# A change to a kernel

A Trainium2 kernel in raw Bass. Each change is traced through the code before it is run; then its result is given, and at the end why.

## The inputs

From the reference program:

~~~python
kernel_name = 'mk_cond_seq_d4_seqx_r4_241ec6'
~~~

The reference program's inputs, by name, type and shape:

~~~text
x: float32 [2, 1024, 288]
cond_1152: float32 [2, 288]
L0_cond_P: float32 [288, 64]
L0_cond_W: float32 [2016, 288]
L0_cond_b: float32 [2016]
L1_cond_w_adaln: float32 [288, 1728]
L1_cond_b_adaln: float32 [1728]
L1_cond_w_qkv: float32 [288, 864]
L1_cond_b_qkv: float32 [864]
L1_cond_w_proj: float32 [288, 288]
L1_cond_b_proj: float32 [288]
L1_cond_w_gate: float32 [288, 4]
L1_cond_w1: float32 [4, 288, 1152]
L1_cond_b1: float32 [4, 1152]
L1_cond_w2: float32 [4, 1152, 288]
L1_cond_b2: float32 [4, 288]
L2_cond_w_qkv: float32 [288, 864]
L2_cond_b_qkv: float32 [864]
L2_cond_w_proj: float32 [288, 288]
L2_cond_b_proj: float32 [288]
L2_cond_qn_g: float32 [18]
L2_cond_qn_b: float32 [18]
L2_cond_kn_g: float32 [18]
L2_cond_kn_b: float32 [18]
L2_cond_w1: float32 [288, 1152]
L2_cond_b1: float32 [1152]
L2_cond_w2: float32 [1152, 288]
L2_cond_b2: float32 [288]
L2_cond_w_ada: float32 [288, 1728]
L2_cond_b_ada: float32 [1728]
L3_cond_W_qkv: float32 [288, 864]
L3_cond_b_qkv: float32 [864]
L3_cond_W_proj: float32 [288, 288]
L3_cond_b_proj: float32 [288]
L3_cond_W_fc1: float32 [288, 1152]
L3_cond_b_fc1: float32 [1152]
L3_cond_W_fc2: float32 [1152, 288]
L3_cond_b_fc2: float32 [288]
L3_cond_W_ada: float32 [288, 1728]
L3_cond_b_ada: float32 [1728]
~~~

## The kernel

This version passes the check below. Parts that the changes do not touch are left out, as marked.

~~~python
from contextlib import ExitStack, contextmanager
from itertools import count
import concourse.bass as bass
from concourse import mybir
F32 = mybir.dt.float32
F32R = mybir.dt.float32r
ACT = mybir.ActivationFunctionType
ALU = mybir.AluOpType
AX = mybir.AxisListType.X
P = 128
NB, SEQ, C = 2, 1024, 288
TOK = NB * SEQ
TILES = TOK // P
TPB = SEQ // P
NH, HD = 16, 18
HP = 32
QUADS = NH // 4
NQ = NB * QUADS
CH = 512
CPB = SEQ // CH
TPC = CH // P
# ... lines 22 to 25 left out
KT = FF // P
NE = 4
RD = 64
SCALE = float(HD) ** -0.5
# ... lines 30 to 32 left out
SUMCOL = HD
@contextmanager
def signals(nc, tag):
    made = []
    def make(name):
        made.append(nc.alloc_semaphore(tag + name))
        return made[-1]
    yield make
    nc.clear_and_free_semaphores(made)
    nc.all_engine_barrier()
# ... lines 43 to 65 stand in the diff
            pool.wait_ge(made, 2)
            pool.affine_select(out=b, in_=b, compare_op=ALU.is_ge, fill=0.0,
                               base=HD - 1, pattern=[[HP, 4], [0, HP]], channel_multiplier=-1).then_inc(made, 1)
            pool.wait_ge(made, 3)
            pool.affine_select(out=b, in_=b, compare_op=ALU.is_ge, fill=0.0,
                               base=HD - 1, pattern=[[0, 4], [-1, HP]], channel_multiplier=0).then_inc(made, 1)
            pool.wait_ge(made, 4)
    center = ctx.enter_context(nc.sbuf_tensor("center", [P, P], F32))
    with nc.Block() as block:
# ... lines 75 to 81 stand in the diff
    gate_scr = nc.dram_tensor("gate_scr", (3, 2, P, NB, C), F32, kind="Internal").ap()
    rot = ctx.enter_context(nc.sbuf_tensor("rot", [RD, NB, RD], F32))
    k.update(fm=fm, gate_scr=gate_scr, rot=rot)
    with ExitStack() as ph:
        sb = lambda n, s, dt=F32: ph.enter_context(nc.sbuf_tensor("c_" + n, s, dt))
        sem = ph.enter_context(signals(nc, "c_"))
        condT = sb("condT", [96, 3, NB])
        sig = sb("sig", [96, 3, NB])
        rep = sb("rep", [96, 3, NB, P])
        wfm = sb("wfm", [96, 2, 3, 4 * CP])
# ... lines 92 to 101 left out
        small, silu_done, sig_done, rep_done = sem("small"), sem("silu"), sem("sig"), sem("rep")
        ada = [sem(f"ada{p}") for p in range(2)]
        rw = [sem(f"rw{p}") for p in range(2)]
        mm_f, mm_g, mm_v, got_f, got_g, got_v, sent = (
            sem("mm_f"), sem("mm_g"), sem("mm_v"), sem("got_f"), sem("got_g"), sem("got_v"), sem("sent"))
        block = ph.enter_context(nc.Block())
        @block.sync
        def _(sp):
# ... lines 110 to 122 left out
            for b in range(NB):
                sp.dma_start(rot[:, b, :], vrow[b:b + 1, :].rearrange("o (i j) -> o i j", i=RD)).then_inc(sent, 16)
            for l in range(3):
                sp.wait_ge(got_g, 4 * (l + 1))
                for g in range(2):
                    sp.dma_start(gate_scr[l, g], gates[l][:, g, :, :]).then_inc(sent, 16)
            sp.wait_ge(sent, 32 + 96)
# ... lines 130 to 141 left out
        def _(dve):
            dve.wait_ge(small, 16 * 9)
            dve.wait_ge(sig_done, 1)
            dve.tensor_tensor(silu[:, :, :], condT[:, :, :], sig[:, :, :], ALU.mult).then_inc(silu_done, 1)
            dve.wait_ge(silu_done, 1)
            dve.tensor_copy(rep[:, :, :, :], silu[:, :, :].unsqueeze(3).broadcast_to([96, 3, NB, P])).then_inc(rep_done, 1)
# ... lines 148 to 151 left out
            for l in range(3):
                dve.wait_ge(mm_f, l + 1)
                dve.tensor_tensor(fm[l][:, :, :, :], psf[:, l % 2, 0:FT * 4 * NB].rearrange("p (f m b) -> p f m b", f=FT, m=4),
                                  bfm[:, l, :, :].unsqueeze(3).broadcast_to([P, FT, 4, NB]), ALU.add).then_inc(got_f, 1)
# ... lines 156 to 194 left out
def rotate(nc, d, k, x):
    ident, rot = k["ident"], k["rot"]
    W = C
    with ExitStack() as ph:
        sb = lambda n, s, dt=F32: ph.enter_context(nc.sbuf_tensor("r_" + n, s, dt))
        sem = ph.enter_context(signals(nc, "r_"))
# ... lines 201 to 205 left out
        sc = sb("sc", [P, 16])
        xT = sb("xT", [96, 3, TOK])
        skew = sb("skew", [RD, 4, RD])
        ex = sb("ex", [RD, 2, 4, RD])
# ... lines 210 to 223 left out
        loaded, xloaded, dv, row, row2, sel_ok, nsq_ok, nrm_ok, upd, mm, dd, xo = (
            sem("loaded"), sem("xloaded"), sem("dve_self"), sem("row"), sem("row2"), sem("sel"), sem("nsq"), sem("nrm"),
# ... lines 226 to 234 left out
        def _(pool):
# ... lines 236 to 242 left out
            pool.affine_select(out=N1[:, 0, :], in_=A[0:RD, 0:RD], compare_op=ALU.is_gt, fill=0.0,
                               base=0, pattern=[[-1, RD]], channel_multiplier=1).then_inc(xo, 1)
# ... lines 245 to 424 left out
        sb = lambda n, s, dt=F32: ph.enter_context(nc.sbuf_tensor(tag + n, s, dt))
        self.k, self.x, self.which, self.l = k, x, which, l
# ... lines 427 to 482 left out
    def transpose(self, pe, i, c):
        pe.wait_ge(self.s_xn, i * CPB + c + 1)
        pe.wait_ge(self.s_y, i * CPB + c + 1)
        for f in range(FT):
            for t in range(TPC):
                r = pe.transpose(self.psT[:, f, t * P:(t + 1) * P], self.xn[:, c, t, f * P:(f + 1) * P], self.k["ident"][:, :])
        r.then_inc(self.s_T, 1)
def project_qkv(nc, d, k, l, x, qk_scr, v_scr):
    norm = l == 1
    RING = 2 if norm else 4
    NQK = 2 * QUADS
    NM, NV = CPB * NQK, CPB * TPC
    MM0 = NM + NV
    with ExitStack() as ph:
        tag = f"q{l}_"
        sb = lambda n, s, dt=F32: ph.enter_context(nc.sbuf_tensor(tag + n, s, dt))
        sem = ph.enter_context(signals(nc, tag))
# ... lines 500 to 530 left out
        sent = [sem(f"sent{n}") for n in range(4)]
        vsent = [sem(f"vsent{n}") for n in range(2)]
        block = ph.enter_context(nc.Block())
        use = lambda i, c, w: i * (NM + NV) + c * (NQK + TPC) + w
# ... lines 535 to 582 left out
        def _(act):
# ... lines 584 to 588 left out
            act.activation(W8[:, :], raw[:, 2, :], ACT.Copy).then_inc(w_h, 1)
            act.wait_ge(small, 48 if norm else 32)
            with act.Fori(0, NB) as i:
                prep.deviation(act, i)
                for c in range(CPB):
                    act.wait_ge(mm, use(i, c + 1, 0))
                    prep.high(act, i, c, XH[:, c, :, :], X8[:, c, :])
                for c in range(CPB):
                    for n in range(NQK if not norm else NQK + 3):
                        if not norm:
                            act.wait_ge(mm, use(i, c, TPC + n) + 1 + MM0)
# ... lines 600 to 608 left out
                        if 2 <= n <= NQK + 1:
# ... lines 610 to 612 left out
                            act.activation(sdev[:, :], psV[:, :], ACT.Sqrt, bias=k["eps"][:, 1:2]).then_inc(p_dev, 1)
                        if n >= 3:
# ... lines 615 to 618 left out
                            act.activation(hst[:, m % 4, :], qn[:, m % 2, :], ACT.Identity,
                                           bias=gb[:, w + 1:w + 2], scale=gb[:, w:w + 1]).then_inc(out_h, 1)
        @block.vector
        def _(dve):
            dve.sem_inc(prep.s_y, 1)
            dve.sem_inc(freed, RING)
            if norm:
                dve.sem_inc(out_l, 2)
                dve.sem_inc(p_rdev, 1)
                dve.sem_inc(p_qn, 2)
            dve.wait_ge(small, 48 if norm else 32)
            with dve.Fori(0, NB) as i:
# ... lines 631 to 633 left out
                for c in range(CPB):
                    for t in range(TPC):
                        dve.wait_ge(mm, use(i, c, t) + 1 + MM0)
                        dve.wait_ge(vsent[t % 2], (i * (NV // 2) + (c * TPC + t) // 2 + 1) * 16)
                        dve.tensor_tensor(vst[:, t % 2, :], ps[:, t % RING, :], bv[:, :], ALU.add).then_inc(freed, 1)
                    for n in range(NQK if not norm else NQK + 3):
                        if not norm:
                            dve.wait_ge(out_h, tile(i, c, n) + 3)
                            dve.wait_ge(mm, use(i, c, TPC + n) + 1 + MM0)
                            slot_free(dve, i, c, n)
                            dve.scalar_tensor_tensor(out=lst[:, n % 4, :], in0=ps[:, (TPC + n) % RING, :],
                                                     scalar=bqk[:, n:n + 1], in1=hst[:, n % 4, :].bitcast(F32),
                                                     op0=ALU.add, op1=ALU.subtract).then_inc(freed, 1)
                            continue
                        if n < NQK:
                            dve.wait_ge(mm, use(i, c, TPC + n) + 1 + MM0)
                            dve.wait_ge(p_cen, tile(i, c, n) + 1)
                            dve.tensor_scalar(praw[:, n % 2, :], ps[:, (TPC + n) % RING, :], bqk[:, n:n + 1], None,
                                              ALU.add).then_inc(freed, 1)
                        if 2 <= n <= NQK + 1:
                            g, m = tile(i, c, n - 2), n - 2
                            w = 2 * (m // QUADS)
                            dve.wait_ge(p_dev, g + 2)
                            dve.wait_ge(p_qn, g + 2)
                            dve.reciprocal(rdev[:, :], sdev[:, :]).then_inc(p_rdev, 1)
                            dve.wait_ge(p_rdev, g + 2)
                            dve.wait_ge(out_h, g + 1)
                            dve.tensor_tensor(qn[:, m % 2, :], psC[:, m % 2, :], rdev[:, :], ALU.mult).then_inc(p_qn, 1)
                            dve.wait_ge(p_qn, g + 3)
                            dve.wait_ge(out_l, g + 1)
                            dve.tensor_scalar(qy[:, m % 2, :], qn[:, m % 2, :], gb[:, w:w + 1], gb[:, w + 1:w + 2],
                                              ALU.mult, ALU.add).then_inc(p_y, 1)
                        if n >= 3:
# ... lines 667 to 670 left out
                            dve.tensor_tensor(lst[:, m % 4, :], qy[:, m % 2, :], hst[:, m % 4, :].bitcast(F32),
                                              ALU.subtract).then_inc(out_l, 1)
        @block.tensor
        def _(pe):
            pe.sem_inc(mm, MM0)
            if norm:
                pe.sem_inc(p_cen, 2)
                pe.sem_inc(p_var, 1)
            pe.wait_ge(w_h, 1)
            pe.wait_ge(w_l, 3)
            with pe.Fori(0, NB) as i:
                for c in range(CPB):
                    prep.transpose(pe, i, c)
                for c in range(CPB):
                    pe.wait_ge(prep.s_l, i * CPB + c + 1 + CPB)
                    pe.wait_ge(prep.s_h, i * CPB + c + 1)
                    for t in range(TPC):
                        pe.wait_ge(freed, use(i, c, t) + 1)
# ... lines 689 to 691 left out
                        terms.append((X8[:, c, cols], W8[:, vw]))
                        for a, (lhs, rhs) in enumerate(terms):
                            r = pe.matmul(ps[:, t % RING, :], lhs, rhs, start=(a == 0), stop=(a == 6))
                        r.then_inc(mm, 1)
                    for n in range(NQK if not norm else NQK + 2):
                        if n < NQK:
                            pe.wait_ge(freed, use(i, c, TPC + n) + 1)
                            cols = slice(n * P, (n + 1) * P)
                            terms = [(w_[:, f, cols], x_[:, c, f, :]) for x_, w_ in ((XH, WH), (XL, WH), (XH, WL)) for f in range(2)]
                            terms.append((W8[:, cols], X8[:, c, :]))
                            for a, (lhs, rhs) in enumerate(terms):
                                r = pe.matmul(ps[:, (TPC + n) % RING, :], lhs, rhs, start=(a == 0), stop=(a == 6))
                            r.then_inc(mm, 1)
                        if norm and 1 <= n <= NQK:
                            g = tile(i, c, n - 1)
                            pe.wait_ge(freed, use(i, c, TPC + n - 1) + 1 + RING)
                            pe.wait_ge(p_qn, g + 1)
                            pe.matmul(psC[:, (n - 1) % 2, :], k["center"][:, :], praw[:, (n - 1) % 2, :],
                                      start=True, stop=True).then_inc(p_cen, 1)
                        if norm and n >= 2:
                            g = tile(i, c, n - 2)
# ... lines 713 to 724 stand in the diff
        sem = ph.enter_context(signals(nc, tag))
        qd = [sb(f"qd{p}", [P, 4, SEQ], F32R) for p in range(2)]
        kd = [sb(f"kd{p}", [P, SEQ], F32R) for p in range(2)]
        qr = [sb(f"qr{p}", [P, 4, SEQ], F32R) for p in range(2)]
        kr = [sb(f"kr{p}", [P, 4, SEQ], F32R) for p in range(2)]
        vq = [sb(f"vq{p}", [P, TPB, P]) for p in range(2)]
        probs = [sb(f"probs{p}", [P, 4, CH]) for p in range(2)]
        mx = sb("mx", [P, 4 * TPB, 2])
        mm_ = sb("mm", [P, 4 * TPB])
# ... lines 734 to 746 stand in the diff
        m_in = [sem(f"m_in{p}") for p in range(2)]
        block = ph.enter_context(nc.Block())
        f = lambda ap: ap.bitcast(F32)
        def unit(scr, n):
# ... lines 751 to 760 stand in the diff
                kk = qk_scr[b % 2, 1, bass.ds(n, 1)].rearrange("o (h e) c -> e (o h) c", h=4)
                eng.dma_start(f(qr[p][HP * b:HP * b + HD, :, :]), q[0:HD]).then_inc(r_in[p], 16)
# ... lines 763 to 770 stand in the diff
                eng.dma_start(f(qr[p][row:row + 1, 2 * half:2 * half + 2, :]).rearrange("o h (t c) -> o (h t) c", c=P),
                              f(src[:, :])).then_inc(m_in[p], 16)
# ... lines 773 to 800 stand in the diff
                    load_v(sp, n + 2, p)
# ... lines 802 to 928 stand in the diff
        sb = lambda n, s, dt=F32: ph.enter_context(nc.sbuf_tensor(tag + n, s, dt))
        sem = ph.enter_context(signals(nc, tag))
        wp = sb("wp", [P, QUADS, C])
        bp = sb("bp", [P, C])
        gate = sb("gate", [P, NB, C])
        t = sb("t", [P, 2, C])
        t2 = sb("t2", [P, 2, C])
        ps = ph.enter_context(nc.psum_tensor(tag + "ps", [P, 4, CH], F32))
        w_in, mm, freed, biased, gated, added = (
            sem("w_in"), sem("mm"), sem("freed"), sem("biased"), sem("gated"), sem("added"))
        block = ph.enter_context(nc.Block())
        @block.sync
        def _(sp):
            sp.dma_start(wp[:, :, :], d[f"wp{l}"]).then_inc(w_in, 16)
            sp.dma_start(bp[:, :], d[f"bp{l}"].partition_broadcast(P)).then_inc(w_in, 16)
            sp.dma_start(gate[:, :, :], k["gate_scr"][l, 0]).then_inc(w_in, 16)
        @block.tensor
        def _(pe):
            pe.wait_ge(w_in, 48)
            for n in range(TILES):
# ... lines 949 to 955 stand in the diff
        def _(dve):
            dve.wait_ge(w_in, 48)
            for n in range(TILES):
                dve.wait_ge(mm, n + 1)
                if n >= 2:
                    dve.wait_ge(gated, n - 1)
                dve.tensor_tensor(t[:, n % 2, :], ps[:, n % 4, 0:C], bp[:, :], ALU.add).then_inc(freed, 1)
        @block.gpsimd
        def _(pool):
            pool.wait_ge(w_in, 48)
            for n in range(TILES):
# ... lines 967 to 969 left out
                pool.tensor_tensor(t2[:, n % 2, :], t[:, n % 2, :], gate[:, n // TPB, :], ALU.mult).then_inc(gated, 1)
                pool.wait_ge(gated, n + 1)
                pool.tensor_tensor(x[:, n, :], x[:, n, :], t2[:, n % 2, :], ALU.add).then_inc(added, 1)
def feed_forward(nc, d, k, l, x):
# ... lines 974 to 977 left out
    M = CHUNKS * KT
    DN0 = 2 * M
    with ExitStack() as outer:
        tag = f"f{l}_"
        osb = lambda n, s, dt=F32: outer.enter_context(nc.sbuf_tensor(tag + n, s, dt))
# ... lines 983 to 993 left out
        with ExitStack() as ph:
            sb = lambda n, s, dt=F32: ph.enter_context(nc.sbuf_tensor(tag + n, s, dt))
            sem = ph.enter_context(signals(nc, tag))
            prep = Prep(nc, ph, sem, k, l, 1, x, tag)
            if moe:
# ... lines 999 to 1003 left out
                psG = ph.enter_context(nc.psum_tensor(tag + "psG", [P, TPB, NE], F32))
                g_in, g_mm, g_got, g_dve, g_exp = sem("g_in"), sem("g_mm"), sem("g_got"), sem("g_dve"), sem("g_exp")
# ... lines 1006 to 1016 left out
            def stack(i, c):
                at = bass.ds(i * SEQ + c * CH, CH)
                return XH[:, :, at], XL[:, :, at], X8[:, at]
            @block.gpsimd
            def _(pool):
                pool.sem_inc(prep.s_l, CPB)
# ... lines 1023 to 1027 left out
            def _(act):
# ... lines 1029 to 1033 left out
                if moe:
                    act.wait_ge(g_dve, 2)
                    act.activation(ee[:, :, :], ee[:, :, :], ACT.Exp).then_inc(g_exp, 1)
            @block.vector
            def _(dve):
                dve.sem_inc(prep.s_y, 1)
                with dve.Fori(0, NB) as i:
# ... lines 1041 to 1043 left out
                    if moe:
                        dve.wait_ge(g_mm, i + 1)
                        dve.tensor_copy(lg[:, bass.ds(i * TPB, TPB), :], psG[:, :, :]).then_inc(g_got, 1)
                if moe:
                    done = count(1)
                    dve.wait_ge(g_got, NB)
                    dve.tensor_reduce(top[:, :], lg[:, :, :], AX, ALU.max).then_inc(g_dve, 1)
                    dve.wait_ge(g_dve, next(done))
                    dve.tensor_tensor(ee[:, :, :], lg[:, :, :], top[:, :].unsqueeze(2).broadcast_to([P, TILES, NE]), ALU.subtract).then_inc(g_dve, 1)
# ... lines 1053 to 1058 left out
                    dve.tensor_reduce(cw[:, :, :], cmp[:, :, :, :], AX, ALU.add).then_inc(g_dve, 1)
# ... lines 1060 to 1063 left out
                    dve.tensor_tensor(cw[:, :, :], cw[:, :, :], ee[:, :, :], ALU.mult).then_inc(g_dve, 1)
                    dve.wait_ge(g_dve, next(done))
                    dve.tensor_reduce(top[:, :], cw[:, :, :], AX, ALU.add).then_inc(g_dve, 1)
                    dve.wait_ge(g_dve, next(done))
                    dve.reciprocal(top[:, :], top[:, :]).then_inc(g_dve, 1)
                    dve.wait_ge(g_dve, next(done))
                    dve.tensor_tensor(cw[:, :, :], cw[:, :, :], top[:, :].unsqueeze(2).broadcast_to([P, TILES, NE]), ALU.mult).then_inc(g_dve, 1)
# ... lines 1071 to 1087 left out
        with ExitStack() as ph:
            sb = lambda n, s, dt=F32: ph.enter_context(nc.sbuf_tensor(tag + n, s, dt))
            sem = ph.enter_context(signals(nc, tag))
# ... lines 1091 to 1115 left out
            def _(sp):
                if moe:
                    with sp.Fori(1, NE) as e:
                        sp.wait_ge(split, e)
                        sp.dma_start(raw1[:, :, :], d[f"w1_{l}"][bass.ds(e, 1)].rearrange("o p f n -> p (o f) n")).then_inc(raw_in, 16)
                        sp.dma_start(raw2[:, :, :], d[f"w2_{l}"][bass.ds(e, 1)].rearrange("o p f n -> p (o f) n")).then_inc(raw_in, 16)
            @block.gpsimd
            def _(pool):
                def body(e, p):
                    pool.wait_ge(raw_in, 32 * (e + 1))
                    pool.wait_ge(dn, DN0 + M * (e - 1))
                    pool.wait_ge(b_in, 16 * (2 + n_exp))
                    pool.tensor_copy(b1e[p][:, :], b1[:, bass.ds(e, 1), :].rearrange("p o n -> p (o n)"))
                    pool.tensor_copy(W1H[p][:, :, :], raw1[:, 0:2, :])
                    pool.tensor_copy(W18[p][:, :], raw1[:, 2, :])
                    pool.tensor_copy(W2H[p][:, :, :], raw2[:, :, :]).then_inc(h_ok, 1)
                    pool.wait_ge(h_ok, 4 * e + 1)
                    pool.tensor_tensor(W1L[p][:, :, :], raw1[:, 0:2, :], W1H[p][:, :, :].bitcast(F32), ALU.subtract).then_inc(h_ok, 1)
                    for n, b in enumerate((1, 3)):
                        pool.wait_ge(h_ok, 4 * e + 2 + n)
                        rows = slice(32 * b, 32 * b + 32)
                        pool.tensor_tensor(W18[p][rows, :], raw1[rows, 2, :], W18[p][rows, :].bitcast(F32), ALU.subtract).then_inc(h_ok, 1)
                    pool.wait_ge(h_ok, 4 * e + 4)
                    pool.tensor_tensor(W2L[p][:, :, :], raw2[:, :, :], W2H[p][:, :, :].bitcast(F32), ALU.subtract).then_inc(split, 1)
                experts(pool, body)
            @block.scalar
            def _(act):
                act.sem_inc(acted, GS)
                def body(e, p):
                    act.wait_ge(split, e + 1)
                    for m in range(M):
                        g = M * e + m
                        act.wait_ge(up, g + 1)
                        act.wait_ge(dn, DN0 + g - GS + 1)
                        act.wait_ge(glow, g + 1)
                        bias = b1e[p][:, m % KT:m % KT + 1]
                        act.activation(gh[:, m % GS, :], psU[:, m % GS, :], func, bias=bias)
                        act.activation(g32[:, m % GS, :], psU[:, m % GS, :], func, bias=bias).then_inc(acted, 1)
                experts(act, body)
            @block.vector
            def _(dve):
                dve.sem_inc(glow, GS)
                dve.sem_inc(taken, TPC)
                dve.wait_ge(b_in, 16 * (2 + n_exp))
                per = (1 if moe else 0) + CHUNKS * TPC * 2
                def body(e, p):
                    before = e * per + (1 if moe else 0)
                    if moe:
                        dve.tensor_copy(cwe[:, :], cw[:, :, bass.ds(e, 1)].rearrange("p t o -> p (t o)")).then_inc(me, 1)
                    def take(c):
                        dve.wait_ge(dn, DN0 + M * e + KT * (c + 1))
                        for t in range(TPC):
                            dve.tensor_tensor(tb[:, t, :], psA[:, t, 0:C], b2[:, bass.ds(e, 1), :].rearrange("p o n -> p (o n)"),
                                              ALU.add).then_inc(taken, 1)
                    def add(c, t):
                        n = c * TPC + t
                        dve.wait_ge(taken, TPC + CHUNKS * TPC * e + TPC * c + t + 1)
                        if moe and n == 0:
                            dve.wait_ge(me, before)
                        dve.scalar_tensor_tensor(
                            out=tb[:, t, :], in0=tb[:, t, :], scalar=cwe[:, n:n + 1] if moe else 1.0,
                            in1=gate[:, n // TPB, :], op0=ALU.mult, op1=ALU.mult).then_inc(me, 1)
                        dve.wait_ge(me, before + 2 * n + 1)
                        dve.tensor_tensor(x[:, n, :], x[:, n, :], tb[:, t, :], ALU.add).then_inc(me, 1)
                        dve.wait_ge(me, before + 2 * n + 2)
                    for m in range(M + 2):
                        g = M * e + m
                        if m < M:
                            dve.wait_ge(acted, g + 1 + GS)
                            dve.wait_ge(dn, DN0 + g - GS + 1)
                            dve.tensor_tensor(gl[:, m % GS, :], g32[:, m % GS, :], gh[:, m % GS, :].bitcast(F32),
                                              ALU.subtract).then_inc(glow, 1)
                        c, r = divmod(m - 2 - (KT - 1), KT)
                        if c >= 0 and r == 0:
                            take(c)
                        if c >= 0 and 1 <= r <= TPC:
                            add(c, r - 1)
                    for t in range(TPC):
                        add(CHUNKS - 1, t)
                experts(dve, body)
            @block.tensor
            def _(pe):
                pe.sem_inc(dn, DN0)
                def down(e, p, m):
                    g, c, kt = M * e + m, m // KT, m % KT
                    pe.wait_ge(glow, g + 1 + GS)
                    for t in range(TPC):
                        if kt == 0:
                            pe.wait_ge(taken, CHUNKS * TPC * e + TPC * c + t + 1)
                        cols = slice(t * P, (t + 1) * P)
                        for a, (lhs, rhs) in enumerate(((gh, W2H), (gl, W2H), (gh, W2L))):
                            r = pe.matmul(psA[:, t, 0:C], lhs[:, m % GS, cols], rhs[p][:, kt, :],
                                          start=(kt == 0 and a == 0), stop=(kt == KT - 1 and a == 2))
                    r.then_inc(dn, 1)
                def body(e, p):
                    pe.wait_ge(split, e + 1)
                    for m in range(M + 2):
                        if m < M:
                            g, c, kt = M * e + m, m // KT, m % KT
                            cols = slice(kt * P, (kt + 1) * P)
                            at = slice(c * CH, (c + 1) * CH)
                            pe.wait_ge(acted, g + 1)
                            terms = [(w_[p][:, f, cols], x_[:, f, at]) for x_, w_ in ((XH, W1H), (XL, W1H), (XH, W1L)) for f in range(2)]
                            terms.append((W18[p][:, cols], X8[:, at]))
                            for a, (lhs, rhs) in enumerate(terms):
                                r = pe.matmul(psU[:, m % GS, :], lhs, rhs, start=(a == 0), stop=(a == 6))
                            r.then_inc(up, 1)
                        if m >= 2:
                            down(e, p, m - 2)
                experts(pe, body)
def build(nc, d, out):
    with ExitStack() as ctx:
        k = {}
        consts(nc, ctx, k)
        x = ctx.enter_context(nc.sbuf_tensor("x", [P, TILES, C], F32))
        qk_scr = nc.dram_tensor("qk_scr", (2, 2, NQ, P, SEQ), F32, kind="Internal").ap()
        v_scr = nc.dram_tensor("v_scr", (NQ, TPB, P, P), F32, kind="Internal").ap()
        condition(nc, ctx, d, k)
        rotate(nc, d, k, x)
# ... lines 1235 to 1241 stand in the diff
        stored = ctx.enter_context(nc.semaphore("stored"))
        with nc.Block() as block:
            @block.sync
            def _(sp):
                sp.dma_start(out.rearrange("b s c -> (b s) c").rearrange("(t p) c -> p t c", p=P), x[:, :, :]).then_inc(stored, 16)
                sp.wait_ge(stored, 16)
_OUT = ((NB, SEQ, C), "float32")
def _layout(a):
    import numpy as np
    z = lambda *s: np.zeros(s, np.float32)
# ... lines 1252 to 1255 left out
    def heads(w, one=None):
        p = z(*w.shape[:-1], NH, HP)
        p[..., :HD] = w.reshape(*w.shape[:-1], NH, HD)
        if one:
            p[..., SUMCOL] = 1.0
        return p.reshape(*w.shape[:-1], NH * HP)
# ... lines 1262 to 1280 left out
    for l, nm in enumerate(names):
# ... lines 1282 to 1290 left out
        d[f"bqk{l}"] = np.ascontiguousarray(np.concatenate([bq, bk]).reshape(2 * QUADS, P).T)
        d[f"bv{l}"] = heads(bqkv[2], True)
        wp = z(NH, HP, C)
        wp[:, :HD] = a[nm["p"]].reshape(NH, HD, C)
        d[f"wp{l}"] = np.ascontiguousarray(wp.reshape(QUADS, P, C).transpose(1, 0, 2))
# ... lines 1296 to 1304 left out
    g = z(4, 4, HP)
# ... lines 1306 to 1324 left out
~~~

## The check

Each version is built for the chip and then run in the instruction-level simulator with its race detector on. The run must end, and the outputs must be finite and agree with the reference within bounds. A version can fail by a data race, a semaphore race, a deadlock, NaN or inf, wrong values, a read of memory that it has not written, or a refusal by the build. The simulator fills memory that was never written with NaN and refuses most reads of bytes that still belong to an earlier tile. The race detector takes semaphore waits and drains, with what follows from them, as order. Queue order serves between TensorE's matmuls and transposes, except in the row-tile case below; on another engine it does not order a compute instruction's write after an earlier compute instruction's read, whatever the distance. It also counts as data races, when nothing orders them, two engines on one PSUM bank and 32-partition quadrant, reads included; two matmuls from different row tiles of one tiling mode into one bank and quadrant; and two Pool instructions in which different Q7 cores both read or both write the same 16 partitions, the cores being counted from each operand's start partition. A wait on an engine's compute instruction covers its earlier compute instructions. Most reads of SBUF or PSUM bytes last written under another tensor's name are refused, padding included.

## Change 1, to the kernel above

~~~diff
--- before.py
+++ after.py
@@ -43,23 +43,22 @@
 def consts(nc, ctx, out):
     ident = ctx.enter_context(nc.sbuf_tensor("ident", [P, P], F32))
     blocks = ctx.enter_context(nc.sbuf_tensor("blocks", [P, P], F32))
-    sumsel = ctx.enter_context(nc.sbuf_tensor("sumsel", [P, P], F32))
+    sumrow = ctx.enter_context(nc.sbuf_tensor("sumrow", [P, 4], F32))
     eps = ctx.enter_context(nc.sbuf_tensor("eps", [P, 2], F32))
     made = ctx.enter_context(nc.semaphore("const_made"))
     with nc.Block() as block:
         @block.gpsimd
         def _(pool):
             pool.memset(ident[:, :], 0.0)
-            pool.memset(sumsel[:, :], 0.0)
+            pool.memset(sumrow[:, :], 0.0)
             pool.memset(eps[:, 0:1], LN_EPS)
             pool.memset(eps[:, 1:2], QK_EPS)
             pool.memset(blocks[:, :], 1.0 / HD).then_inc(made, 1)
             pool.wait_ge(made, 1)
             pool.affine_select(out=ident[:, :], in_=ident[:, :], compare_op=ALU.not_equal, fill=1.0,
                                base=0, pattern=[[-1, P]], channel_multiplier=1)
-            v = sumsel[:, :].rearrange("p (a m) -> p a m", a=4)
-            pool.affine_select(out=v, in_=v, compare_op=ALU.not_equal, fill=1.0,
-                               base=-SUMCOL, pattern=[[-HP, 4], [0, HP]], channel_multiplier=1)
+            pool.affine_select(out=sumrow[:, :], in_=sumrow[:, :], compare_op=ALU.not_equal, fill=1.0,
+                               base=-SUMCOL, pattern=[[-HP, 4]], channel_multiplier=1)
             b = blocks[:, :].rearrange("p (a m) -> p a m", a=4)
             pool.affine_select(out=b, in_=b, compare_op=ALU.is_ge, fill=0.0,
                                base=0, pattern=[[-HP, 4], [0, HP]], channel_multiplier=1).then_inc(made, 1)
@@ -75,7 +74,7 @@
         @block.vector
         def _(dve):
             dve.tensor_tensor(center[:, :], ident[:, :], blocks[:, :], ALU.subtract)
-    out.update(ident=ident, blocks=blocks, sumsel=sumsel, eps=eps, center=center)
+    out.update(ident=ident, blocks=blocks, sumrow=sumrow, eps=eps, center=center)
 def condition(nc, ctx, d, k):
     silu = ctx.enter_context(nc.sbuf_tensor("siluT", [96, 3, NB], F32))
     fm = [ctx.enter_context(nc.sbuf_tensor(f"fm{l}", [P, FT, 4, NB], F32)) for l in range(3)]
@@ -713,12 +712,28 @@
                             pe.wait_ge(p_sq, g + 1)
                             pe.wait_ge(p_dev, g + 1)
                             pe.matmul(psV[:, :], k["blocks"][:, :], sq[:, :], start=True, stop=True).then_inc(p_var, 1)
+RING = 3
+EARLY = 18
+def ring_plan(find, ahead):
+    seq = []
+    if find:
+        seq += [("max", e) for e in range(EARLY, NMX)]
+        seq.insert(NMX // 2 + 4 - EARLY, ("turn", 0))
+        early = [("max2", e) for e in range(EARLY if ahead else 0)]
+        early.insert(4, ("turn", 1))
+        seq += early
+    steps = [seq[len(seq) * s // NS:len(seq) * (s + 1) // NS] for s in range(NS)]
+    for half, s in ((1, 1), (0, TPB + 1)):
+        steps[s].append(("sums", half))
+        steps[s + 1].append(("spread", half))
+    return steps
+NS = 2 * TPB
+NMX = 4 * TPB * 2
+WIDTH = lambda kind: 2 if kind == "turn" else 1
+UNIT_USES = NMX + 2 * 2 + 4
+FIRST_USES = NMX + 2 * 2 + EARLY
+assert UNIT_USES % RING == 0 and EARLY % RING == 0
 def attend(nc, d, k, l, qk_scr, v_scr, oT):
-    NS = 2 * TPB
-    NMX = 4 * TPB * 2
-    USES = NMX + 2
-    TURN = (40, USES - 1)
-    RING = 3
     with ExitStack() as ph:
         tag = f"a{l}_"
         sb = lambda n, s, dt=F32: ph.enter_context(nc.sbuf_tensor(tag + n, s, dt))
@@ -734,13 +749,13 @@
         mh = [sb(f"mh{p}", [2 * TPB, P], F32R) for p in range(2)]
         ml = [sb(f"ml{p}", [2 * TPB, P], F32R) for p in range(2)]
         u = sb("u", [P, CH])
-        rs = sb("rs", [P, CH])
+        inv = sb("inv", [P, TPC, 4])
         psS = ph.enter_context(nc.psum_tensor(tag + "psS", [P, 4, CH], F32))
         psO = ph.enter_context(nc.psum_tensor(tag + "psO", [P, CH], F32))
         psM = ph.enter_context(nc.psum_tensor(tag + "psM", [P, RING, CH], F32))
-        zeroed, mx_ready, mx_free, comb, mh_ok, sc, ex, pv, u_ok, bc, rec, o_ok = (
-            sem("zeroed"), sem("mx_ready"), sem("mx_free"), sem("comb"), sem("mh_ok"), sem("sc"),
-            sem("ex"), sem("pv"), sem("u_ok"), sem("bc"), sem("rec"), sem("o_ok"))
+        zero_d, zeroed, ring_ready, ring_free, comb, mh_ok, sc, ex, pv, u_ok, inv_ok, o_ok = (
+            sem("zero_d"), sem("zeroed"), sem("ring_ready"), sem("ring_free"), sem("comb"), sem("mh_ok"), sem("sc"),
+            sem("ex"), sem("pv"), sem("u_ok"), sem("inv_ok"), sem("o_ok"))
         d_in = [sem(f"d_in{p}") for p in range(2)]
         r_in = [sem(f"r_in{p}") for p in range(2)]
         v_in = [sem(f"v_in{p}") for p in range(2)]
@@ -751,10 +766,10 @@
             return scr[bass.ds(n, 1)].rearrange("o p c -> p (o c)")
         def load_d(eng, n, p):
             q, kk = qk_scr[0, 0], qk_scr[0, 1]
+            eng.dma_start(f(kd[p][:, :]), unit(kk, n)).then_inc(d_in[p], 16)
             for h in range(4):
                 r = slice(HP * h, HP * h + HD)
                 eng.dma_start(f(qd[p][r, h, :]), unit(q[:, r, :], n)).then_inc(d_in[p], 16)
-            eng.dma_start(f(kd[p][:, :]), unit(kk, n)).then_inc(d_in[p], 16)
         def load_r(eng, n, p):
             for b in range(4):
                 q = qk_scr[b // 2, 0, bass.ds(n, 1)].rearrange("o (h e) c -> e (o h) c", h=4)
@@ -763,8 +778,7 @@
                 eng.dma_start(f(kr[p][HP * b:HP * b + HD + 1, :, :]), kk[0:HD + 1]).then_inc(r_in[p], 16)
         def load_v(eng, n, p):
             eng.dma_start(vq[p][:, :, :], v_scr[bass.ds(n, 1)].rearrange("o t p c -> p (o t) c")).then_inc(v_in[p], 16)
-        def load_m(eng, n, p, half):
-            eng.wait_ge(mx_free, RING + USES * n + TURN[half] + 1)
+        def load_m(eng, p, half):
             for b in range(4):
                 src = (mh if b < 2 else ml)[half]
                 row = HP * b + HD
@@ -773,28 +787,53 @@
         def iterations(eng, body):
             with eng.Fori(0, NQ // 2 - 1) as i:
                 for p in range(2):
-                    body(i * 2 + p, i, p, True, True)
-            for p in range(2):
-                body(NQ - 2 + p, NQ // 2 - 1, p, False, p == 0)
+                    body(i * 2 + p, i, p, FIRST_USES + (i * 2 + p) * UNIT_USES, True, True)
+            start = FIRST_USES + (NQ - 2) * UNIT_USES
+            body(NQ - 2, NQ // 2 - 1, 0, start, True, False)
+            body(NQ - 1, NQ // 2 - 1, 1, start + UNIT_USES - EARLY, False, False)
+        def uses(find, ahead):
+            at, steps = 0, []
+            for step in ring_plan(find, ahead):
+                steps.append([])
+                for kind, e in step:
+                    steps[-1].append((kind, e, at, (FIRST_USES + at) % RING))
+                    at += WIDTH(kind)
+            return steps
+        first = [("max", e) for e in range(NMX)]
+        first.insert(NMX // 2 + 4, ("turn", 0))
+        first += [("max2", e) for e in range(EARLY)]
+        first.insert(NMX + 1 + 4, ("turn", 1))
+        opening, at = [], 0
+        for kind, e in first:
+            opening.append((kind, e, at, at % RING))
+            at += WIDTH(kind)
+        assert at == FIRST_USES
+        opening_turn = [a for kind, e, a, b in opening if kind == "turn"]
+        END = FIRST_USES + NQ * UNIT_USES - EARLY - (UNIT_USES - 4)
         @block.sync
         def _(sp):
+            sp.wait_ge(zero_d, 1)
+            load_d(sp, 0, 0)
             sp.wait_ge(zeroed, 1)
-            for p in range(2):
-                load_d(sp, p, p)
+            load_d(sp, 1, 1)
+            sp.wait_ge(zeroed, 3)
             load_r(sp, 0, 0)
             load_v(sp, 0, 0)
+            sp.wait_ge(zeroed, 5)
             load_r(sp, 1, 1)
             load_v(sp, 1, 1)
             for half in range(2):
-                load_m(sp, 0, 0, half)
-            def body(n, i, p, load, find):
-                if load:
-                    sp.wait_ge(mx_ready, USES * (n + 1))
+                sp.wait_ge(ring_free, RING + opening_turn[half] + 2)
+                load_m(sp, 0, half)
+            def body(n, i, p, start, find, ahead):
+                if ahead:
+                    sp.wait_ge(ring_ready, start)
                     load_d(sp, n + 2, p)
-                if find:
-                    for half in range(2):
-                        load_m(sp, n + 1, 1 - p, half)
-                if load:
+                turns = {e: a for step in uses(find, ahead) for kind, e, a, b in step if kind == "turn"}
+                for half in turns:
+                    sp.wait_ge(ring_free, RING + start + turns[half] + 2)
+                    load_m(sp, 1 - p, half)
+                if ahead:
                     sp.wait_ge(sc, 2 * NS * (n + 1))
                     load_r(sp, n + 2, p)
                     sp.wait_ge(pv, 2 + NS * (n + 1))
@@ -802,127 +841,153 @@
             iterations(sp, body)
         @block.gpsimd
         def _(pool):
-            for t in (*qd, *qr, *kr):
-                r = pool.memset(t[:, :, :].bitcast(F32), 0.0)
-            r.then_inc(zeroed, 1)
-            pool.sem_inc(o_ok, 1)
-            def body(n, i, p, load, find):
-                for half in range(2):
-                    pool.wait_ge(rec, 2 * n + half + 2)
-                    pool.tensor_tensor(oT[:, bass.ds(n, 1), half * CH:(half + 1) * CH].rearrange("p o c -> p (o c)"),
-                                       u[:, :], rs[:, :], ALU.mult).then_inc(o_ok, 1)
-            iterations(pool, body)
+            pool.memset(u[:, :], 1.0).then_inc(u_ok, 1)
+            pool.memset(f(qd[1][:, :, :]), 0.0).then_inc(zeroed, 1)
+            for p in range(2):
+                pool.memset(f(qr[p][:, :, :]), 0.0).then_inc(zeroed, 1)
+                pool.memset(f(kr[p][:, :, :]), 0.0).then_inc(zeroed, 1)
         @block.scalar
         def _(act):
             act.sem_inc(ex, 2)
-            def body(n, i, p, load, find):
-                for s in range(NS):
-                    for pr in range(2):
-                        act.wait_ge(sc, 2 * NS * n + 2 * s + pr + 1)
-                        act.wait_ge(pv, NS * n + s + 1)
-                        act.activation(probs[s % 2][:, 2 * pr:2 * pr + 2, :], psS[:, 2 * pr:2 * pr + 2, :],
-                                       ACT.Exp, scale=SCALE).then_inc(ex, 1)
-                    if s in (TPB, NS - 1):
-                        half = s // (NS - 1)
-                        act.wait_ge(pv, 2 + NS * n + TPB * (half + 1))
-                        act.wait_ge(o_ok, 2 * n + half + 1)
-                        act.activation(u[:, :], psO[:, :], ACT.Copy).then_inc(u_ok, 1)
+            def exps(n, s):
+                for pr in range(2):
+                    act.wait_ge(sc, 2 * NS * n + 2 * s + pr + 1)
+                    act.wait_ge(pv, NS * n + s + 1)
+                    act.activation(probs[s % 2][:, 2 * pr:2 * pr + 2, :], psS[:, 2 * pr:2 * pr + 2, :],
+                                   ACT.Exp, scale=SCALE).then_inc(ex, 1)
+            def take(n, half):
+                act.wait_ge(pv, 2 + NS * n + TPB * (half + 1))
+                act.wait_ge(o_ok, 2 * n + half + 1)
+                act.activation(u[:, :], psO[:, :], ACT.Copy).then_inc(u_ok, 1)
+            exps(0, 0)
+            def body(n, i, p, start, find, ahead):
+                for s in range(1, NS):
+                    exps(n, s)
+                    if s == TPB:
+                        take(n, 0)
+                if find:
+                    exps(n + 1, 0)
+                take(n, 1)
             iterations(act, body)
         @block.vector
         def _(dve):
-            dve.sem_inc(mx_free, RING)
-            dve.sem_inc(rec, 1)
-            def find_max(m, j0, j1, sent=None):
-                for j in range(j0, j1):
-                    dve.wait_ge(mx_ready, USES * m + j + 1)
-                    if j in TURN:
-                        half = TURN.index(j)
-                        src = psM[0:2 * TPB, j % RING, 0:P]
-                        if half == 0 and sent:
-                            sent()
-                        dve.tensor_scalar(mh[half][:, :], src, -1.0, None, ALU.mult).then_inc(mh_ok, 1)
-                        dve.wait_ge(mh_ok, 2 * m + half + 1)
-                        dve.scalar_tensor_tensor(out=ml[half][:, :], in0=src, scalar=-1.0, in1=f(mh[half][:, :]),
-                                                 op0=ALU.mult, op1=ALU.subtract).then_inc(mx_free, 1)
-                        continue
-                    e = j - (j > TURN[0])
-                    if e == 0 and sent:
-                        dve.wait_ge(comb, 2 * m)
-                    dve.tensor_reduce(mx[:, e // 2, e % 2:e % 2 + 1], psM[:, j % RING, :], AX, ALU.max).then_inc(mx_free, 1)
+            dve.memset(f(qd[0][:, :, :]), 0.0).then_inc(zero_d, 1)
+            dve.sem_inc(ring_free, RING)
+            def serve(kind, e, use, bank, m, n, sent=None):
+                dve.wait_ge(ring_ready, use + WIDTH(kind))
+                if kind == "max":
+                    dve.tensor_reduce(mx[:, e // 2, e % 2:e % 2 + 1], psM[:, bank, :], AX, ALU.max).then_inc(ring_free, 1)
                     if (e + 1) % (NMX // 2) == 0:
                         half = e // (NMX // 2)
                         cols = slice(half * 2 * TPB, (half + 1) * 2 * TPB)
-                        dve.wait_ge(mx_free, RING + USES * m + j + 1)
+                        dve.wait_ge(ring_free, RING + use + 1)
                         dve.tensor_tensor(mm_[:, cols], mx[:, cols, 0], mx[:, cols, 1], ALU.max).then_inc(comb, 1)
-            def invert(n, half):
-                dve.wait_ge(bc, 2 * n + half + 1)
-                dve.wait_ge(o_ok, 2 * n + half + 1)
-                dve.reciprocal(rs[:, :], psO[:, :]).then_inc(rec, 1)
-            find_max(0, 0, USES)
-            def body(n, i, p, load, find):
+                elif kind == "turn":
+                    src = psM[0:2 * TPB, bank, 0:P]
+                    if sent and e == 0:
+                        sent()
+                    dve.tensor_scalar(mh[e][:, :], src, -1.0, None, ALU.mult).then_inc(mh_ok, 1)
+                    dve.wait_ge(mh_ok, 2 * m + e + 1)
+                    dve.scalar_tensor_tensor(out=ml[e][:, :], in0=src, scalar=-1.0, in1=f(mh[e][:, :]),
+                                             op0=ALU.mult, op1=ALU.subtract).then_inc(ring_free, 2)
+                elif kind == "sums":
+                    dve.reciprocal(inv[:, :, :], psM[:, bank, 0:TPC * 4].rearrange("p (t h) -> p t h", h=4)).then_inc(inv_ok, 1)
+                    dve.wait_ge(inv_ok, 2 * n - e + 1)
+                    dve.sem_inc(ring_free, 1)
+                else:
+                    dve.wait_ge(u_ok, 2 * n - e + 1)
+                    dve.tensor_tensor(oT[:, bass.ds(n + 1 - e, 1), e * CH:(e + 1) * CH].rearrange("p o c -> p (o c)"),
+                                      u[:, :], psM[:, bank, :], ALU.mult).then_inc(o_ok, 1)
+                    dve.wait_ge(o_ok, 2 * n - e + 1)
+                    dve.sem_inc(ring_free, 1)
+            for kind, e, use, bank in opening:
+                if kind == "max2" and e == 0:
+                    dve.wait_ge(comb, 2)
+                serve("max" if kind == "max2" else kind, e, use, bank, 0, 0)
+            def body(n, i, p, start, find, ahead):
                 sent = lambda: dve.wait_ge(m_in[p], 128 * (i + 1))
-                mid = 50
-                if find:
-                    find_max(n + 1, 0, mid, sent)
-                invert(n, 0)
-                if find:
-                    find_max(n + 1, mid, USES, sent)
-                invert(n, 1)
+                for step in uses(find, ahead):
+                    for kind, e, at, bank in step:
+                        if kind == "max2" and e == 0:
+                            dve.wait_ge(comb, 2 * (n + 2))
+                        serve("max" if kind == "max2" else kind, e, start + at, bank, n + 1, n, sent)
             iterations(dve, body)
+            serve("sums", 1, END, END % RING, None, NQ)
+            serve("spread", 1, END + 1, (END + 1) % RING, None, NQ)
         @block.tensor
         def _(pe):
             pe.sem_inc(pv, 2)
-            def find_max(m, pm, j0, j1):
-                for j in range(j0, min(j1, USES)):
-                    pe.wait_ge(mx_free, USES * m + j + 1)
-                    if j in TURN:
-                        half = TURN.index(j)
-                        pe.wait_ge(comb, 2 * m + half + 1)
-                        pe.transpose(psM[0:2 * TPB, j % RING, 0:P], mm_[:, half * 2 * TPB:(half + 1) * 2 * TPB],
-                                     k["ident"][:, :]).then_inc(mx_ready, 1)
-                        continue
-                    e = j - (j > TURN[0])
+            def fill(kind, e, use, bank, m, pm, n):
+                pe.wait_ge(ring_free, use + 1)
+                if kind == "max":
                     h, t, kh = e // (2 * TPB), e // 2 % TPB, e % 2
-                    pe.matmul(psM[:, j % RING, :], qd[pm][:, h, t * P:(t + 1) * P], kd[pm][:, kh * CH:(kh + 1) * CH],
-                              start=True, stop=True).then_inc(mx_ready, 1)
+                    pe.matmul(psM[:, bank, :], qd[pm][:, h, t * P:(t + 1) * P], kd[pm][:, kh * CH:(kh + 1) * CH],
+                              start=True, stop=True).then_inc(ring_ready, 1)
+                elif kind == "turn":
+                    pe.wait_ge(comb, 2 * m + e + 1)
+                    pe.transpose(psM[0:2 * TPB, bank, 0:P], mm_[:, e * 2 * TPB:(e + 1) * 2 * TPB],
+                                 k["ident"][:, :]).then_inc(ring_ready, 2)
+                elif kind == "sums":
+                    pe.wait_ge(u_ok, 2 * n - e + 1)
+                    for t in range(TPC):
+                        r = pe.matmul(psM[:, bank, 4 * t:4 * t + 4], u[:, t * P:(t + 1) * P], k["sumrow"][:, :],
+                                      start=True, stop=True)
+                    r.then_inc(ring_ready, 1)
+                else:
+                    pe.wait_ge(inv_ok, 2 * n - e + 1)
+                    for t in range(TPC):
+                        r = pe.matmul(psM[:, bank, t * P:(t + 1) * P], inv[:, t, :].unsqueeze(2).broadcast_to([P, 4, HP]),
+                                      k["ident"][:, :], start=True, stop=True)
+                    r.then_inc(ring_ready, 1)
+            def scores(n, p, s, pr):
+                half, kt = s // TPB, s % TPB
+                pe.wait_ge(ex, 2 * NS * n + 2 * s + pr + 1)
+                for h in (2 * pr, 2 * pr + 1):
+                    r = pe.matmul(psS[:, h, :], kr[p][:, h, kt * P:(kt + 1) * P],
+                                  qr[p][:, h, half * CH:(half + 1) * CH], start=True, stop=True)
+                r.then_inc(sc, 1)
             def pv_step(n, i, p, s):
                 half, kt = s // TPB, s % TPB
                 if s == 0:
                     pe.wait_ge(v_in[p], 16 * (i + 1))
                 if kt == 0:
-                    pe.wait_ge(rec, 2 * n + half + 1)
+                    pe.wait_ge(u_ok, 2 * n + half + 1)
                 pe.wait_ge(ex, 2 + 2 * NS * n + 2 * s + 2)
                 for h in range(4):
                     r = pe.matmul(psO[HP * h:HP * (h + 1), :], vq[p][:, kt, HP * h:HP * (h + 1)], probs[s % 2][:, h, :],
                                   start=(kt == 0), stop=(kt == TPB - 1))
                 r.then_inc(pv, 1)
-            def spread(n, half):
-                pe.wait_ge(u_ok, 2 * n + half + 1)
-                pe.matmul(psO[:, :], k["sumsel"][:, :], u[:, :], start=True, stop=True).then_inc(bc, 1)
-            pe.wait_ge(d_in[0], 80)
-            find_max(0, 0, 0, USES)
-            def body(n, i, p, load, find):
+            def loaded(n, i, p):
                 pe.wait_ge(r_in[p], 128 * (i + 1))
                 pe.wait_ge(m_in[p], 128 * (i + 1))
-                if find:
-                    pe.wait_ge(d_in[1 - p], 80 * (i + 1 + p))
+            pe.wait_ge(d_in[0], 80)
+            for kind, e, use, bank in opening:
+                if kind == "max2" and e == 0:
+                    pe.wait_ge(d_in[1], 80)
+                fill("max" if kind == "max2" else kind, e, use, bank, 0, int(kind == "max2"), 0)
+            loaded(0, 0, 0)
+            for pr in range(2):
+                scores(0, 0, 0, pr)
+            def body(n, i, p, start, find, ahead):
+                plan = uses(find, ahead)
                 for s in range(NS):
-                    half, kt = s // TPB, s % TPB
+                    if s == NS - 1 and find:
+                        loaded(n + 1, i + p, 1 - p)
+                    cut = len(plan[s]) // 2
                     for pr in range(2):
-                        pe.wait_ge(ex, 2 * NS * n + 2 * s + pr + 1)
-                        for h in (2 * pr, 2 * pr + 1):
-                            r = pe.matmul(psS[:, h, :], kr[p][:, h, kt * P:(kt + 1) * P],
-                                          qr[p][:, h, half * CH:(half + 1) * CH], start=True, stop=True)
-                        r.then_inc(sc, 1)
-                        if find:
-                            find_max(n + 1, 1 - p, 5 * s + 2 * pr, 5 * s + 2 + 3 * pr)
-                    if s == TPB + 1:
-                        spread(n, 0)
-                    if s:
-                        pv_step(n, i, p, s - 1)
-                pv_step(n, i, p, NS - 1)
-                spread(n, 1)
+                        if s < NS - 1:
+                            scores(n, p, s + 1, pr)
+                        elif find:
+                            scores(n + 1, 1 - p, 0, pr)
+                        for kind, e, at, bank in plan[s][cut * pr:cut if pr == 0 else None]:
+                            if kind == "max2" and e == 0:
+                                pe.wait_ge(d_in[p], 80 * (i + 2))
+                            fill("max" if kind == "max2" else kind, e, start + at, bank, n + 1,
+                                 p if kind == "max2" else 1 - p, n)
+                    pv_step(n, i, p, s)
             iterations(pe, body)
+            fill("sums", 1, END, END % RING, None, None, NQ)
+            fill("spread", 1, END + 1, (END + 1) % RING, None, None, NQ)
 def project_out(nc, d, k, l, x, oT):
     with ExitStack() as ph:
         tag = f"p{l}_"
@@ -949,7 +1014,7 @@
                 if n >= 4:
                     pe.wait_ge(freed, n - 3)
                 for q in range(QUADS):
-                    o = oT[:, n // TPB * QUADS + q, n % TPB * P:(n % TPB + 1) * P]
+                    o = oT[:, 1 + n // TPB * QUADS + q, n % TPB * P:(n % TPB + 1) * P]
                     r = pe.matmul(ps[:, n % 4, 0:C], o, wp[:, q, :], start=(q == 0), stop=(q == QUADS - 1))
                 r.then_inc(mm, 1)
         @block.vector
@@ -1235,7 +1300,7 @@
         for l in range(3):
             project_qkv(nc, d, k, l, x, qk_scr, v_scr)
             with ExitStack() as att:
-                oT = att.enter_context(nc.sbuf_tensor(f"oT{l}", [P, NQ, SEQ], F32))
+                oT = att.enter_context(nc.sbuf_tensor(f"oT{l}", [P, NQ + 1, SEQ], F32))
                 attend(nc, d, k, l, qk_scr, v_scr, oT)
                 project_out(nc, d, k, l, x, oT)
             feed_forward(nc, d, k, l, x)
~~~

### Trace

1. The hunks, in order.
   - consts: `sumsel` [P,P] becomes `sumrow` [P,4], with the affine_select altered to suit.
   - Module level: `RING = 3`, `ring_plan`, `NS`, `NMX`, `UNIT_USES`, `FIRST_USES`.
   - attend: `rs` becomes `inv` [P,TPC,4]; the semaphores become `ring_ready`, `ring_free`, `u_ok`, `inv_ok`, `o_ok`, `zero_d`.
   - load_d has kd first; load_m loses its wait; sp waits in stages.
   - Pool keeps only memsets, with `u` set to 1.0.
   - ACT takes psO one step later; DVE gets `serve`; PE gets `fill`, with scores one step ahead.
   - `oT` gains a leading slot, and project_out reads at `1 +`.

2. Constants. NS=16, NMX=64, UNIT_USES=72, FIRST_USES=64+4+18=86. In ring_plan with both flags true there are 46 max, 18 max2 and 2 turns of width 2, so 68 uses, plus 2 sums and 2 spreads, making 72. Unit 6 (find, not ahead) has 46+4+4=54, which is 72-18. Unit 7 has 4. Starts are 86+72n, with unit 6 at 518 and unit 7 at 572. END=86+576-18-68=576=572+4. Bank offsets agree, since 72, 18 and 54 are multiples of 3.

3. consts. `sumrow` is 1 where p-18-32a is 0, so rows 18, 50, 82 and 114, one per head. The memset is covered by `pool.wait_ge(made, 1)`. A matmul of u against sumrow gives [128 tokens, 4 heads]; the spread matmul of broadcast `inv` against ident gives [128 rows, 128 tokens]. The shapes hold, and both outputs stay in one bank.

4. Opening loads. zero_d≥1 covers qd[0]; zeroed 1, 3 and 5 cover qd[1], then qr/kr[0], then qr/kr[1], in Pool order. kd is wholly loaded. Each load_d gives 80; the unit n+2 load on buffer p is number i+2, and max2 waits `80 * (i + 2)`. load_d(n+2) overwrites qd[p] after `ring_ready >= start`, by which count every max of unit n has completed.

5. Ring. A fill at use U waits ring_free≥U+1, meaning uses through U-3 are freed. A turn adds 2 on each side and its load_m waits RING+a+2. The arithmetic holds if every free is given only after the read. The Trainium skill speaks of compute semaphores rising by 1; a then_inc of 2 is no stated refusal, so nothing can be concluded there.

6. Does the count in sums and spread match the increments? u_ok: Pool gives 1, then take(n,half) brings it to 2n+half+2. Sums half 0 in body n need take(n,0), so 2n+2; sums half 1 need take(n-1,1), so 2n+1. The code waits `pe.wait_ge(u_ok, 2 * n - e + 1)`: 2n+1 for e=0 and 2n for e=1. That is one short. For n=0, e=1 it is a wait for 0.

7. Is it closed elsewhere in PE's stream? `pe.wait_ge(u_ok, 2 * n + half + 1)` in pv_step at kt==0 gives 2n+1 at s=0 and 2n+2 at s=8. Sums stand in steps 1 and 9, after those calls. Inside the bodies, then, the earlier wait supplies the missing count.

8. After the last body: `fill("sums", 1, END, ...)` with n=NQ=8 waits u_ok≥16. Counts: Pool 1, takes (0,0) through (7,0) 15, total 16. take(7,1) makes 17. The last pv_step at kt==0 also waited only for 16. The ring wait is ring_free≥577, which reaches uses through 573 and says nothing of take(7,1). ACT runs `act.activation(u[:, :], psO[:, :], ACT.Copy)` when pv reaches 130, that is after pv_step 15, exactly when PE issues the END sums reading `u`. PE's read and ACT's write of u have no order between them.

9. inv_ok has the same shape. The sums of body n, e=1, are increment 2n+1; e=0 is 2n+2. The spread waits 2n and 2n+1. In a full body the spread at +13 needs ring_free through +10, and max reduces at +9 and +10 follow the sums (at +8) on DVE, so their increments cover the reciprocal. In body 7 there are no maxes: the sums use is 572 and the spread 573. The spread waits inv_ok≥14, already met by bodies 0 to 6, and ring_free≥574, which reaches use 570. So PE reads `inv` while the reciprocal of 572 may be pending: unordered. END repeats it: inv_ok≥16 is met by body 7, while the END reciprocal is the 17th.

10. The frees. After the reciprocal comes `dve.wait_ge(inv_ok, 2 * n - e + 1)`, meant to hold `dve.sem_inc(ring_free, 1)` until the read of psM is over. In body 0, e=1, it waits for 0, so the free can precede the reciprocal's end. The Trainium skill's PSUM page states that a sequencer increment can fire while an earlier engine instruction is in flight. PE's fill at +11 on the same bank needs only increments through +8, so its matmul can write psM under DVE's read. The spread's wait on o_ok is short in the same way: its own increment is 2n+1 for e=1, and 2n is awaited. Here too the bank can be refilled during the multiply.

11. Could the early sem_inc also be a semaphore race? The reduces at +6 and +7 may still be pending when it fires, so a ring_free count may be met by different increments. Whether a checker treats the two DVE forms as unordered is not stated; this stays a second possibility.

12. ACT and deadlock. take(n,0) needs o_ok≥2n+1, given by spread half 1 in step 2; take(n,1) needs 2n+2, from step 10. exps(n+1,0) before take(n,1) needs scores issued by PE at s=15, before pv_step 15. Turn 1 lies near step 12, ahead of loaded(n+1) at step 15. No cycle appears. oT indices: e=1 in body 0 writes slot 0 as a dummy, e=0 writes n+1, END writes slot 8; the readers use 1 to 8.

13. Weighing. Every `2 * n - e + 1` wait is one short. Some sites are rescued by neighbouring waits, but the psM refill after the early free (body 0 on), inv in body 7, and u and inv at END are not. Wrong values in the last half would follow, yet the unordered accesses are met first. The forecast is a data race, with a semaphore race on ring_free as the lesser possibility.

Verdict before the run: it fails with a data race (chance of passing: 4 in 100).

### Result

The version was refused by the build.

~~~text
AssertionError: matmul: the stationary operand (lhsT) lowers to [[16, 128], [1, 4], [0, 32]], which must be a [K, M] pattern with exactly one free dimension (got 3 dims including the partition dim); slice or rearrange lhsT so its free dims merge (the compiler back end: "RHS AP can only have one free dimension")
  line 988, in _: iterations(pe, body)
  line 790, in iterations: body(i * 2 + p, i, p, FIRST_USES + (i * 2 + p) * UNIT_USES, True, True)
  line 985, in body: fill("max" if kind == "max2" else kind, e, start + at, bank, n + 1,
  line 939, in fill: r = pe.matmul(psM[:, bank, t * P:(t + 1) * P], inv[:, t, :].unsqueeze(2).broadcast_to([P, 4, HP]),
~~~

## Trying a fix

The message gives lhsT as [[16, 128], [1, 4], [0, 32]]: partition step 16 (the row of `inv`), four heads, then a zero-step repeat of 32. Steps 1 and 0 cannot merge, so the `broadcast_to([P, 4, HP])` that the change put in the spread matmul leaves two free dimensions. The repeat can lie in memory: the reciprocal's input can be broadcast instead, and `inv` then holds 128 adjacent columns per `t`.

The build hid two more faults, mended too. Steps 6 to 10 show the five `2 * n - e + 1` waits one short: increment 2n+2-e is needed. With `ahead` false, 48 entries over 16 steps put turn 1 in step 15, behind `loaded(n + 1, ...)`, which needs that turn's DMA: a deadlock in unit 6. Fourteen steps put it in 13.

~~~diff
--- before.py
+++ after.py
@@ -723,5 +723,6 @@
         early.insert(4, ("turn", 1))
         seq += early
-    steps = [seq[len(seq) * s // NS:len(seq) * (s + 1) // NS] for s in range(NS)]
+    last = NS if ahead else NS - 2
+    steps = [seq[len(seq) * s // last:len(seq) * (s + 1) // last] for s in range(NS)]
     for half, s in ((1, 1), (0, TPB + 1)):
         steps[s].append(("sums", half))
@@ -750,5 +751,5 @@
         ml = [sb(f"ml{p}", [2 * TPB, P], F32R) for p in range(2)]
         u = sb("u", [P, CH])
-        inv = sb("inv", [P, TPC, 4])
+        inv = sb("inv", [P, TPC * 4, HP])
         psS = ph.enter_context(nc.psum_tensor(tag + "psS", [P, 4, CH], F32))
         psO = ph.enter_context(nc.psum_tensor(tag + "psO", [P, CH], F32))
@@ -892,12 +893,12 @@
                                              op0=ALU.mult, op1=ALU.subtract).then_inc(ring_free, 2)
                 elif kind == "sums":
-                    dve.reciprocal(inv[:, :, :], psM[:, bank, 0:TPC * 4].rearrange("p (t h) -> p t h", h=4)).then_inc(inv_ok, 1)
-                    dve.wait_ge(inv_ok, 2 * n - e + 1)
+                    dve.reciprocal(inv[:, :, :], psM[:, bank, 0:TPC * 4].unsqueeze(2).broadcast_to([P, TPC * 4, HP])).then_inc(inv_ok, 1)
+                    dve.wait_ge(inv_ok, 2 * n - e + 2)
                     dve.sem_inc(ring_free, 1)
                 else:
-                    dve.wait_ge(u_ok, 2 * n - e + 1)
+                    dve.wait_ge(u_ok, 2 * n - e + 2)
                     dve.tensor_tensor(oT[:, bass.ds(n + 1 - e, 1), e * CH:(e + 1) * CH].rearrange("p o c -> p (o c)"),
                                       u[:, :], psM[:, bank, :], ALU.mult).then_inc(o_ok, 1)
-                    dve.wait_ge(o_ok, 2 * n - e + 1)
+                    dve.wait_ge(o_ok, 2 * n - e + 2)
                     dve.sem_inc(ring_free, 1)
             for kind, e, use, bank in opening:
@@ -929,5 +930,5 @@
                                  k["ident"][:, :]).then_inc(ring_ready, 2)
                 elif kind == "sums":
-                    pe.wait_ge(u_ok, 2 * n - e + 1)
+                    pe.wait_ge(u_ok, 2 * n - e + 2)
                     for t in range(TPC):
                         r = pe.matmul(psM[:, bank, 4 * t:4 * t + 4], u[:, t * P:(t + 1) * P], k["sumrow"][:, :],
@@ -935,7 +936,7 @@
                     r.then_inc(ring_ready, 1)
                 else:
-                    pe.wait_ge(inv_ok, 2 * n - e + 1)
+                    pe.wait_ge(inv_ok, 2 * n - e + 2)
                     for t in range(TPC):
-                        r = pe.matmul(psM[:, bank, t * P:(t + 1) * P], inv[:, t, :].unsqueeze(2).broadcast_to([P, 4, HP]),
+                        r = pe.matmul(psM[:, bank, t * P:(t + 1) * P], inv[:, 4 * t:4 * t + 4, :].rearrange("p h m -> p (h m)"),
                                       k["ident"][:, :], start=True, stop=True)
                     r.then_inc(ring_ready, 1)
~~~

Four adjacent rows of 32 merge into one free dimension of 128, so the matmul should build. `inv` grows from 64 to 2048 bytes per partition, the size `rs` had. The raised waits peak at 17 at END, which `u_ok`, `inv_ok` and `o_ok` each reach, so none asks for a count out of reach; use counts stay. What remains is a fault in a path the build had not reached, such as an ordering the detector does not grant. Chance of passing: 77 in 100.

The patched version passed the check.

The run confirms that the patched version builds and passes; it was not run on a chip. The patch cures the refused operand and keeps the change, giving up 1984 bytes per partition and, in unit 6, maxes in the last two steps. No run tested the raised waits or the step cut alone. "Steps 6 to 10 show the five" is false: they show four, and `dve.wait_ge(u_ok, ...)` is covered only by step 13's "Every".

## Why change 1 failed

The rule comes from the message: a matmul's stationary operand is a [K, M] pattern with exactly one free dimension, and a total of 128 columns is not enough by itself. The builder reached the call while tracing the first loop body, before any ordering was examined. Before the change the spread matmul took `k["sumsel"][:, :]`, a stored [P, P] tensor whose columns are one run.

On a chip. The build refuses this version, so no program exists and nothing reaches a chip.

The trace in hindsight. Step 3 went wrong. From the output's shape it concluded "The shapes hold", taking a broadcast view of the right total size for a legal stationary operand. Writing out steps and counts from `sb("inv", [P, TPC, 4])` would have shown the refusal.

The short waits of steps 6 to 10 are real by the code, but their effect in the failing version was not run, since the build stopped first; step 13's forecast of a data race missed the refusal. The patched version raises each by one, on DVE and PE. The raised `u_ok` wait on DVE adds no order there: PE has already waited for that count before the sums.

Step 12's "No cycle appears" is also false. In body 6 `early` is empty, so `early.insert(4, ("turn", 1))` appends turn 1 last. PE would stop at `loaded(n + 1, i + p, 1 - p)` in step 15, waiting for a load that needs the turn PE fills only afterwards. That deadlock was not run either; the line `last = NS if ahead else NS - 2` removes it.

Step 1's "ACT takes psO one step later" holds only for half 1 in the bodies with `find` true; half 0 is still taken after the exps of step `TPB`, as before the change.

To carry over. When a change passes a broadcast or rearranged view as a matmul's stationary operand, write its step and count pairs and check that the free dims merge into one. When a schedule is cut by list position, also run the shortened unit by hand, since an insert into an empty list lands at the end.
